# A change to a kernel

A Trainium2 kernel in raw Bass. Each change is traced through the code before it is run; then its result is given, and at the end why.

## The inputs

From the reference program:

~~~python
kernel_name = 'mk_adj_resnorm_d1_adj_r2_4501f5'
~~~

The reference program's inputs, by name, type and shape:

~~~text
x: float32 [8192, 128]
adj: float32 [8192, 8192]
L0_gnn_Wq: float32 [128, 128]
L0_gnn_bq: float32 [128]
L0_gnn_Wk: float32 [128, 128]
L0_gnn_bk: float32 [128]
L0_gnn_Wv: float32 [128, 128]
L0_gnn_bv: float32 [128]
L0_gnn_Ws: float32 [128, 128]
L0_gnn_bs: float32 [128]
L0_gnn_Wb: float32 [384, 1]
~~~

## The kernel

This version passes the check below. Parts that the changes do not touch are left out, as marked.

~~~python
import concourse.bass as bass
from concourse import mybir
from contextlib import ExitStack
F32 = mybir.dt.float32
BF16 = mybir.dt.bfloat16
U32 = mybir.dt.uint32
I32 = mybir.dt.int32
ALU = mybir.AluOpType
ACT = mybir.ActivationFunctionType
AX = mybir.AxisListType.X
P = 128
N = 8192
D = 128
H, C = 4, 32
T = N // P
SCALE = float(C) ** -0.5
EPS = 1e-5
MASKED = -1e30
FLOOR = -1e29
TINY = 1e-30
GROUP = 4
GROUPS = T // GROUP
PARTS = 4
PART = N // PARTS
ADJ_RING = PARTS + 1
SLABS = 16
WORD = N // SLABS
SLABS_A_PART = SLABS // PARTS
LEVELS = 3
CODE = 512
BASE = 127 * CODE
USED = -4.0e7
FIRST_PACK = 7
WINDOWS = [[2, 3], [4, 5, 6, 7]] + [list(range(t, t + 8)) for t in range(8, T, 8)]
WINDOW = 8
SCAN_FROM = WINDOWS[1][0]
LISTED = [0, 74, 61, 57, 49, 42, 40, 38, 34, 35, 34, 28, 33, 30, 28, 28, 28, 27, 26, 23, 23, 23, 24, 22, 22, 24, 23, 21,
          23, 21, 21, 19, 21, 21, 19, 17, 20, 21, 21, 18, 20, 19, 17, 22, 18, 19, 19, 17, 19, 16, 19, 22, 21, 17, 16, 21,
          19, 17, 17, 17, 17, 14, 16, 17]
SLOTS = [0, 74, 61, 39, 49, 31, 27, 23, 35, 25, 23, 21, 19, 17, 16, 14, 28, 19, 17, 15, 14, 13, 12, 10,
         24, 16, 14, 13, 12, 11, 10, 8, 21, 14, 13, 12, 11, 10, 9, 7, 22, 14, 12, 11, 9, 8, 7, 6,
         22, 12, 11, 10, 9, 8, 7, 6, 19, 12, 10, 9, 8, 7, 6, 5]
TOP = 80
MAX_S = 24
RING = 3
RECS = 10
STAGES = 8
REC = 212
LIST_AT = D
NODE_AT = D + TOP
DEGREE_MAX = 1023
GATHER_US = 1.3
SCAN_US = 15.0
LEAD = 4
BEHIND = 4
def chunks(p):
    n = -(-SLOTS[p] // MAX_S)
    return [SLOTS[p] // n + (c < SLOTS[p] % n) for c in range(n)]
def n_chunks(p):
    return len(chunks(p))
UNITS = [(p, c) for p in range(1, T) for c in range(n_chunks(p))]
UNIT_OF = {pc: k for k, pc in enumerate(UNITS)}
SIZES = [chunks(p)[c] for p, c in UNITS]
WINDOW_OF = {t: w for w, tiles in enumerate(WINDOWS) for t in tiles}
def scan_plan():
    at, t, credit = {}, WINDOWS[1][0], 0.0
    for k, (p, c) in enumerate(UNITS):
        credit = min(credit + GATHER_US * (SIZES[k] + (2 if c == 0 else 0)) / SCAN_US, 1.5)
        if credit >= 1 and t < T:
            at[k], t, credit = t, t + 1, credit - 1
    return at
SCAN_AT = scan_plan()
LISTED_AT = {t: k for k, t in SCAN_AT.items()}
KEYS_AT = {LISTED_AT[tiles[-1]]: w for w, tiles in enumerate(WINDOWS) if w > 0}
RANK_AT = {k + 1: w for k, w in KEYS_AT.items()}
PLACE_AT = {k + 2: w for k, w in KEYS_AT.items()}
SCATTER_AT = {min(k + 4, UNIT_OF[WINDOWS[w][0], 0] - 1): w for k, w in KEYS_AT.items()}
def load_plan():
    at = {}
    scattered = {w: k for k, w in SCATTER_AT.items()}
    for p in range(WINDOWS[1][0], T):
        k = max(scattered[WINDOW_OF[p]], UNIT_OF[max(p - LEAD, 1), 0])
        at.setdefault(k, []).append(p)
    return at
LOAD_AT = load_plan()
def multi_upto(p):
    return sum(n_chunks(v) > 1 for v in range(1, p + 1))
def first_slot(p, c):
    return sum(chunks(p)[:c])
def slots_landed(k):
    return 16 * sum(s for j, s in enumerate(SIZES[:k + 1]) if j % RING == k % RING)
def part_no(t, h):
    return PARTS * (t - 1) + h
def list_rounds(t):
    return LISTED[t] // 8 + 1
def list_width(t):
    return max(LISTED[u] for u in WINDOWS[WINDOW_OF[t]]) if t > 1 else LISTED[1]
def rec_loads(p):
    return 16 * ((p - 1) // RECS + 1 if p % RECS else p // RECS)
def gnn_resnorm_kernel(nc, x, adj, Wq, bq, Wk, bk, Wv, bv, Ws, bs, Wb, x_cols, out):
    outer = ExitStack()
    with outer:
        kv_dram = nc.dram_tensor("kv_rows", (N, 2 * D), F32, kind="Internal").ap()
        rec_dram = nc.dram_tensor("node_records", (N, REC), F32, kind="Internal").ap()
        def keep(name, shape, dt):
            return outer.enter_context(nc.sbuf_tensor(name, shape, dt))
        ident = keep("ident", [P, P], F32)
        gate_w = keep("gate_w", [P, 2 * D], F32)
# ... lines 109 to 120 left out
def sparse_tiles(nc, x, adj, Wq, bq, Wk, bk, Wv, bv, Ws, bs, Wb, kv_dram, x_cols, rec_dram, ident, gate_w, eps_col, tile_list,
                 n_dense, w_all, b_row, bk_col, bq_col, ones, out):
    ctx = ExitStack()
    with ctx:
        def sb(name, shape, dt):
            return ctx.enter_context(nc.sbuf_tensor("s_" + name, shape, dt))
        def bank(name, width=512):
            return ctx.enter_context(nc.psum_tensor("s_" + name, [P, width], F32))
        def sem(name):
            return ctx.enter_context(nc.semaphore("s_" + name))
        b_kv = sb("b_kv", [P, 2 * D], F32)
        wb_row = sb("wb_row", [1, 3 * D], F32)
        gw_row = sb("gw_row", [1, 2 * D], F32)
        adj_in = sb("adj_in", [P, ADJ_RING, PART], F32)
# ... lines 135 to 149 left out
        top = sb("top", [P, TOP], F32)
# ... lines 151 to 186 left out
        node_id = sb("node_id", [P, T], U32)
# ... lines 188 to 213 left out
        ps_x = bank("ps_x")
# ... lines 215 to 217 left out
        weights_in = sem("weights_in")
        x_loaded = [sem(f"x_loaded{i}") for i in range(4)]
        consts = sem("consts")
        bias_spread = sem("bias_spread")
        bias_copied = sem("bias_copied")
        gate_summed = sem("gate_summed")
        gate_spread = sem("gate_spread")
        gate_ready = sem("gate_ready")
        places_ready = sem("places_ready")
        bits_ready = sem("bits_ready")
        first_listed = sem("first_listed")
        kv_summed = sem("kv_summed")
        kv_ready = sem("kv_ready")
        kv_stored = [sem(f"kv_stored{i}") for i in range(STAGES)]
        adj_loaded = [sem(f"adj_loaded{i}") for i in range(ADJ_RING)]
        masked = sem("masked")
# ... lines 234 to 269 left out
        POOL_CONSTS = 24 + len(steps) + len(WINDOWS) + (T - 1) + (WINDOW - 1)
        def need(eng, sem, value):
            if value > 0:
                eng.wait_ge(sem, value)
        block = ctx.enter_context(nc.Block())
        @block.sync
        def _(sp):
# ... lines 277 to 282 left out
            for k, w in enumerate((Wq, Ws)):
                sp.dma_start(w_all[:, (2 + k) * D:(3 + k) * D], w).then_inc(weights_in, 16)
            for k, b in enumerate((bq, bs)):
                sp.dma_start(b_row[0:1, (2 + k) * D:(3 + k) * D], b.rearrange("(a c) -> a c", a=1)).then_inc(weights_in, 16)
            sp.dma_start(wb_row[:], Wb.rearrange("c a -> a c")).then_inc(weights_in, 16)
            sp.dma_start(bk_col[:], bk.rearrange("(c a) -> c a", a=1)).then_inc(weights_in, 16)
            sp.dma_start(bq_col[:], bq.rearrange("(c a) -> c a", a=1)).then_inc(weights_in, 16)
            sp.dma_start(rec_in[:, 1, 0:D], x[P:2 * P, :]).then_inc(rec_loaded[1], 16)
            def place_x(w):
                first, n = WINDOWS[w][0], len(WINDOWS[w])
                if w >= 2:
                    sp.wait_ge(scattered[w - 2], 16 * len(WINDOWS[w - 2]))
                sp.dma_start(rec[:, w % 2, 0:n, 0:D], x[first * P:(first + n) * P, :].rearrange("(j p) c -> p j c", p=P)
                             ).then_inc(x_placed[w], 16)
            def load_adj(q):
                t, h = 1 + q // PARTS, q % PARTS
                sp.wait_ge(masked, q - ADJ_RING + 1)
                sp.dma_start(adj_in[:, q % ADJ_RING], adj[t * P:(t + 1) * P, h * PART:(h + 1) * PART]
                             ).then_inc(adj_loaded[q % ADJ_RING], 16)
            def load_record(p):
                sp.wait_ge(scattered[WINDOW_OF[p]], 16 * len(WINDOWS[WINDOW_OF[p]]))
                need(sp, y_stored[p % RECS], 16 * ((p - 1) // RECS))
                sp.dma_start(rec_in[:, p % RECS], rec_dram[p * P:(p + 1) * P, :]).then_inc(rec_loaded[p % RECS], 16)
            for w in range(2):
                place_x(w)
            q = ADJ_RING
            for g in range(GROUPS):
                row = g * GROUP * P
                sp.wait_ge(kv_ready, 2 * (g + 1))
                sp.dma_start(kv_dram[row:row + GROUP * P, :].rearrange("(j p) c -> p j c", p=P),
                             kv_stage[:, g % STAGES]).then_inc(kv_stored[g % STAGES], 16)
                if FIRST_PACK <= g < FIRST_PACK + 2 * PARTS:
                    load_adj(q)
                    q += 1
            while q < PARTS * SCAN_FROM + ADJ_RING:
                load_adj(q)
                q += 1
            for p in WINDOWS[0]:
                load_record(p)
            place_x(2)
            for k in range(len(UNITS)):
                if k in SCATTER_AT and SCATTER_AT[k] + 2 < len(WINDOWS):
                    place_x(SCATTER_AT[k] + 2)
                for p in LOAD_AT.get(k, []):
                    load_record(p)
                if k in SCAN_AT:
                    while q < min(PARTS * (SCAN_AT[k] + 1) + ADJ_RING, PARTS * (T - 1)):
                        load_adj(q)
                        q += 1
            for r in range(RECS):
                sp.wait_ge(y_stored[r], 16 * sum(p % RECS == r for p in range(1, T)))
        @block.gpsimd
        def _(pool):
            nc.gpsimd.memset(ident[:], 0.0).then_inc(consts, 1)
# ... lines 337 to 339 left out
            nc.gpsimd.memset(place_w[:], 1.0).then_inc(consts, 1)
            pool.wait_ge(consts, 5)
            nc.gpsimd.affine_select(out=ident[:], in_=ident[:], compare_op=ALU.not_equal, fill=1.0, base=0,
                                    pattern=[[-1, P]], channel_multiplier=1).then_inc(consts, 1)
            pool.wait_ge(consts, 6)
            nc.gpsimd.iota(words[64:65, :], pattern=[[0, 2], [-1, WORD // 2]], base=WORD // 2 - 1, channel_multiplier=0,
                           allow_small_or_imprecise_dtypes=True).then_inc(consts, 1)
            pool.wait_ge(consts, 7)
            nc.gpsimd.iota(order[:], pattern=[[-1, T]], base=T, channel_multiplier=0,
                           allow_small_or_imprecise_dtypes=True).then_inc(consts, 1)
            pool.wait_ge(consts, 8)
            nc.gpsimd.iota(node_id[:], pattern=[[P, T]], base=0, channel_multiplier=1).then_inc(consts, 1)
            pool.wait_ge(consts, 9)
            nc.gpsimd.iota(node_key[:], pattern=[[-P, T]], base=N - 1, channel_multiplier=-1,
                           allow_small_or_imprecise_dtypes=True).then_inc(consts, 1)
# ... lines 355 to 361 left out
            nc.gpsimd.memset(one_col[:], 1.0).then_inc(consts, 1)
            nc.gpsimd.memset(floor_col[:], float(1 << 24)).then_inc(consts, 1)
            nc.gpsimd.memset(left_over[:, 0:1], 0.0).then_inc(consts, 1)
            nc.gpsimd.memset(not_below[:, 0:1], 0.0).then_inc(consts, 1)
            nc.gpsimd.memset(slot_step[:], 0.0).then_inc(consts, 1)
            nc.gpsimd.memset(rec[:, :, :, D:], 0.0).then_inc(consts, 1)
            for t in range(1, T):
                nc.gpsimd.memset(listed[:, t:t + 1], float(8 * list_rounds(t))).then_inc(consts, 1)
            nc.gpsimd.memset(slot_last[:, 1:2], float(SLOTS[1])).then_inc(consts, 1)
            for tiles in WINDOWS:
                nc.gpsimd.memset(slot_last[:, tiles[0]:tiles[-1] + 1], float(SLOTS[tiles[-1]])).then_inc(consts, 1)
            for k in range(WINDOW - 1):
                nc.gpsimd.memset(rank_edge[:, k:k + 1], float(P * (k + 1))).then_inc(consts, 1)
            pool.wait_ge(consts, 23)
            for tiles, k, step in steps:
                nc.gpsimd.memset(slot_step[:, tiles[0]:tiles[-1] + 1, k:k + 1], float(step)).then_inc(consts, 1)
            pool.wait_ge(consts, POOL_CONSTS)
            last_node = pool.to_reg(N - 1)
            def scatter_records(w):
                pool.wait_ge(x_placed[w], 16)
                pool.wait_ge(spots_ready, w + 1)
                for j, t in enumerate(WINDOWS[w]):
                    nc.gpsimd.indirect_dma_start(
                        out=rec_dram[:, :], out_offset=bass.IndirectOffsetOnAxis(ap=spot[:, t:t + 1], axis=0),
                        in_=rec[:, w % 2, j], in_offset=None,
                        bounds_check=last_node, oob_is_err=False).then_inc(scattered[w], 16)
            def store_rows(p):
                r = p % RECS
                pool.wait_ge(y_ready, p)
                nc.gpsimd.indirect_dma_start(
                    out=out[:, :], out_offset=bass.IndirectOffsetOnAxis(ap=rec_in_u[:, r, NODE_AT:NODE_AT + 1], axis=0),
                    in_=y_out[:, r], in_offset=None,
                    bounds_check=last_node, oob_is_err=False).then_inc(y_stored[r], 16)
            for b in range(STAGES):
                pool.wait_ge(kv_stored[b], 16 * (GROUPS // STAGES))
            pool.wait_ge(first_listed, 1)
            for k, (p, c) in enumerate(UNITS):
                if k == 1:
                    scatter_records(0)
                if k in SCATTER_AT:
                    scatter_records(SCATTER_AT[k])
                if c == 0 and p > 1:
                    pool.wait_ge(rec_loaded[p % RECS], rec_loads(p))
                need(pool, summed, k + 1 - RING)
                for s in range(SIZES[k]):
                    col = LIST_AT + first_slot(p, c) + s
                    nc.gpsimd.indirect_dma_start(
                        out=kv[:, k % RING, s], out_offset=None, in_=kv_dram[:, :],
                        in_offset=bass.IndirectOffsetOnAxis(ap=rec_in_u[:, p % RECS, col:col + 1], axis=0),
                        bounds_check=last_node, oob_is_err=False).then_inc(gathered[k % RING], 16)
                if c == n_chunks(p) - 1 and p > BEHIND:
                    store_rows(p - BEHIND)
            for p in range(T - BEHIND, T):
                store_rows(p)
        @block.tensor
        def _(pe):
            def project_kv(g):
                pe.wait_ge(x_loaded[g // 4], 16)
                for half in range(2):
                    b = 2 * g + half
                    need(pe, kv_ready, b + 1 - 4)
                    for j in range(2):
                        k = g * GROUP + 2 * half + j
                        last = nc.tensor.matmul(ps_kv[b % 4][:, j * 2 * D:(j + 1) * 2 * D], xT[:, k * P:(k + 1) * P],
                                                w_all[:, 0:2 * D], start=True, stop=True)
                    last.then_inc(kv_summed, 1)
            def pack_part(t, h):
                w, k = ps_w[t % 2], part_no(t, h)
                if h == 0:
                    need(pe, words_checked, t - 2)
                    nc.tensor.matmul(w[:], place_w[:], place[:], start=True, stop=False)
                pe.wait_ge(masked, k + 1)
                for s in range(SLABS_A_PART):
                    slab = h * SLABS_A_PART + s
                    last = nc.tensor.matmul(w[:], bit_w[:, SLABS - 1 - slab], mask[:, k % 2, s * WORD:(s + 1) * WORD],
                                            start=False, stop=(slab == SLABS - 1))
                last.then_inc(part_packed, 1)
            def pack_words(t):
                for h in range(PARTS):
                    pack_part(t, h)
            def spread_keys(w):
                n = len(WINDOWS[w])
                pe.wait_ge(diag_ready, w + 1)
                need(pe, ranked, w)
                for b in range(0, n, 4):
                    m = min(n - b, 4)
                    last = nc.tensor.matmul(ps_key[:, b * P:(b + m) * P], ones_sq[:],
                                            diag[:, b:b + m].rearrange("p a c -> p (a c)"), start=True, stop=True)
                last.then_inc(keys_spread, 1)
            def turn_rows(p):
                pe.wait_ge(rec_loaded[p % RECS], rec_loads(p))
                need(pe, xs_ready, p - 1)
                nc.tensor.transpose(ps_x[:, 0:P], rec_in[:, p % RECS, 0:D], ident[:]).then_inc(rows_turned, 1)
            def project_qr(p):
                pe.wait_ge(xs_ready, p)
                need(pe, q_used, p - 2)
                nc.tensor.matmul(ps_q[p % 2][:, 0:2 * D], ones[:], b_row[0:1, 2 * D:4 * D], start=True, stop=False)
                nc.tensor.matmul(ps_q[p % 2][:, 0:2 * D], xs[:, p % 2], w_all[:, 2 * D:4 * D], start=False,
                                 stop=True).then_inc(q_ready, 1)
            pe.wait_ge(consts, 6)
            pe.wait_ge(kv_weights, 16 * 4)
            nc.tensor.matmul(ps_key[:, 0:2 * D], ones[:], b_row[0:1, 0:2 * D], start=True, stop=True).then_inc(bias_spread, 1)
            pe.wait_ge(places_ready, 1)
            pe.wait_ge(bits_ready, 1)
            for g in range(GROUPS):
                if g == 1:
                    pe.wait_ge(bias_copied, 1)
                project_kv(g)
                k = g - FIRST_PACK
                if 0 <= k < PARTS * 2:
                    pack_part(1 + k // PARTS, k % PARTS)
            pe.wait_ge(kv_ready, 2 * GROUPS)
            pe.wait_ge(gate_summed, 1)
            nc.tensor.matmul(ps_x[:, 0:2 * D], ones[:], gw_row[:], start=True, stop=True).then_inc(gate_spread, 1)
            pack_words(3)
            pe.wait_ge(gate_ready, 1)
            turn_rows(1)
            project_qr(1)
            pe.wait_ge(consts, 12)
            spread_keys(0)
            pack_words(4)
            for k, (p, c) in enumerate(UNITS):
                if c == 0 and p + 1 < T:
                    turn_rows(p + 1)
                scan = k in SCAN_AT and SCAN_AT[k] + 1 < T
                if scan:
                    pack_part(SCAN_AT[k] + 1, 0)
                    pack_part(SCAN_AT[k] + 1, 1)
                if c == 0 and p + 1 < T:
                    project_qr(p + 1)
                if scan:
                    pack_part(SCAN_AT[k] + 1, 2)
                    pack_part(SCAN_AT[k] + 1, 3)
                pe.wait_ge(weighted, k + 1)
                for s in range(SIZES[k]):
                    last = nc.tensor.matmul(acc[:, c * D:(c + 1) * D], ident[:], kv[:, k % RING, s, D:2 * D],
                                            start=(s == 0), stop=(s == SIZES[k] - 1))
                last.then_inc(summed, 1)
                if k in RANK_AT:
                    spread_keys(RANK_AT[k])
            pe.wait_ge(over_ready, 1)
            nc.tensor.matmul(ps_x[0:1, 0:T], one_col[:], over[:], start=True, stop=True).then_inc(over_summed, 1)
        @block.scalar
        def _(act):
            act.preload_act_table_set("natural_log_exp_and_others")
            def mask_part(t, h):
                q = part_no(t, h)
                act.wait_ge(adj_loaded[q % ADJ_RING], 16 * (q // ADJ_RING + 1))
                need(act, part_packed, q - 1)
                nc.scalar.activation(mask[:, q % 2], adj_in[:, q % ADJ_RING], ACT.Sign,
                                     accum_out=edges[:, t, h:h + 1]).then_inc(masked, 1)
            def check_words(t):
                act.wait_ge(words_taken, t)
                nc.scalar.activation(word_sign[:], ps_w[t % 2][:], ACT.Sign, bias=floor_col[:],
                                     accum_out=not_below[:, t:t + 1]).then_inc(words_checked, 1)
            def mask_tile(t):
                for h in range(PARTS):
                    mask_part(t, h)
            def rank_window(w):
                n = len(WINDOWS[w])
                act.wait_ge(keys_spread, w + 1)
                for t in WINDOWS[w]:
                    act.drain()
                    last = nc.scalar.activation(signs[:, 0:n * P], ps_key[:, 0:n * P], ACT.Sign, bias=neg_key[:, t:t + 1],
                                                accum_out=ahead[:, t:t + 1])
                last.then_inc(ranked, 1)
            def copy_xs(p):
                act.wait_ge(rows_turned, p)
                need(act, q_ready, p - 2)
                nc.scalar.copy(xs[:, p % 2], ps_x[:, 0:P]).then_inc(xs_ready, 1)
            def copy_r(p):
                act.wait_ge(q_ready, p)
                nc.scalar.copy(o_r[:, p % RING, D:2 * D], ps_q[p % 2][:, D:2 * D]).then_inc(r_copied, 1)
            def exp_chunk(k):
                p, w = UNITS[k][0], SIZES[k] * H
                act.wait_ge(shifted, k + 1)
                nc.scalar.activation(e[p % 2][:, 0:w], sc[:, H:H + w], ACT.Exp, scale=SCALE).then_inc(expd, 1)
            def gate_exp(p):
                r = p % 2
                act.wait_ge(z_ready, p)
                nc.scalar.activation(ez[:, r:r + 1], z[:, r:r + 1], ACT.Exp, scale=-1.0).then_inc(ez_ready, 1)
            def spread_of_y(p):
                r = p % 2
                act.wait_ge(var_ready, p)
                nc.scalar.activation(lnv[:], mv[:, r, 1:2], ACT.Ln, bias=eps_col[:])
                act.drain()
                nc.scalar.activation(rstd[:, r:r + 1], lnv[:], ACT.Exp, scale=-0.5).then_inc(rstd_ready, 1)
            act.wait_ge(x_loaded[0], 16)
            for q in range(ADJ_RING):
                act.dma_start(adj_in[:, q], adj[(1 + q // PARTS) * P:(2 + q // PARTS) * P,
                                                q % PARTS * PART:(q % PARTS + 1) * PART]).then_inc(adj_loaded[q], 16)
            act.wait_ge(consts, 6)
            for s in range(SLABS):
                last = nc.scalar.mul(bit_w[:, s], ident[:], float(CODE << s))
            last.then_inc(bits_ready, 1)
            mask_tile(1)
            act.wait_ge(consts, 19)
            mask_tile(2)
            check_words(1)
            mask_tile(3)
            check_words(2)
            copy_xs(1)
            copy_r(1)
            check_words(3)
            rank_window(0)
            mask_tile(4)
            for k, (p, c) in enumerate(UNITS):
                t = SCAN_AT.get(k, T)
                scan = t + 1 < T
                if scan:
                    mask_part(t + 1, 0)
                    mask_part(t + 1, 1)
                if c == 0 and p + 1 < T:
                    copy_xs(p + 1)
                exp_chunk(k)
                if scan:
# ... lines 578 to 597 left out
        def _(dve):
            def score_chunk(k):
# ... lines 600 to 622 left out
                nc.vector.tensor_tensor(sc_sh, sc_sh, peak[:, r, c].unsqueeze(1).to_broadcast([P, s, H]),
                                        ALU.subtract).then_inc(shifted, 1)
            def weigh_chunk(k):
                p, c = UNITS[k]
                r, b, s = p % 2, k % RING, SIZES[k]
                dve.wait_ge(expd, k + 1)
                v = kv[:, b, 0:s, D:2 * D].rearrange("p s (h c) -> p s h c", h=H)
                e_sh = e[r][:, 0:s * H].rearrange("p (s h) -> p s h", h=H)
                nc.vector.tensor_tensor(v, v, e_sh.unsqueeze(3).to_broadcast([P, s, H, C]), ALU.mult).then_inc(weighted, 1)
                last = nc.vector.tensor_reduce(dens[:, r, c], e[r][:, 0:s * H].rearrange("p (s h) -> p h s", h=H), AX,
                                               ALU.add)
                if c == n_chunks(p) - 1:
                    last.then_inc(q_used, 1)
            def take_words(t):
                w = ps_w[t % 2]
                dve.wait_ge(part_packed, part_no(t, PARTS - 1) + 1)
                nc.vector.max(wtop[:, 0:8], w[:])
                dve.drain()
                for k in range(1, list_rounds(t)):
                    last = nc.vector.match_replace(words[:], wtop[:, 8 * k - 8:8 * k], w[:] if k == 1 else words[:], USED)
                    if k == 1:
                        last.then_inc(words_taken, 1)
                    dve.drain()
                    nc.vector.max(wtop[:, 8 * k:8 * k + 8], words[:])
                    dve.drain()
            def list_edges(t):
                rounds, width = list_rounds(t), list_width(t)
                n = 8 * rounds
                w = WINDOW_OF.get(t)
                slot = rec_in_u[:, 1] if t == 1 else rec_u[:, w % 2, t - WINDOWS[w][0]]
                nc.vector.tensor_copy(wint[:, 0:n], wtop[:, 0:n])
                dve.drain()
                nc.vector.tensor_scalar(wpos[:, 0:n], wint[:, 0:n], CODE - 1, None, ALU.bitwise_and)
                nc.vector.tensor_scalar(whigh[:, 0:n], wint[:, 0:n], 9, None, ALU.arith_shift_right)
                dve.drain()
                nc.vector.tensor_scalar(wlev[:, 0, 0:n], whigh[:, 0:n], 32768.0, None, ALU.add)
                dve.drain()
                for k in range(1, LEVELS):
                    nc.vector.tensor_scalar(whigh[:, 0:n], wlev[:, k - 1, 0:n].bitcast(I32), 0x7F800000, None,
                                            ALU.bitwise_and)
                    dve.drain()
                    nc.vector.tensor_tensor(wlev[:, k, 0:n], wlev[:, k - 1, 0:n], whigh[:, 0:n].bitcast(F32), ALU.subtract)
                    dve.drain()
                nc.vector.tensor_scalar(wexp[:, :, 0:n], wlev[:, :, 0:n].bitcast(I32), 23, None, ALU.logical_shift_right)
                dve.drain()
                nc.vector.tensor_scalar(whigh[:, 0:n], wlev[:, LEVELS - 1, 0:n].bitcast(I32), 0x7F800000, None,
                                        ALU.bitwise_and)
                all_cand = cand[:, 0:LEVELS * n]
                nc.vector.scalar_tensor_tensor(out=all_cand.rearrange("p (l n) -> p l n", l=LEVELS), in0=wexp[:, :, 0:n],
                                               scalar=float(CODE),
                                               in1=wpos[:, 0:n].unsqueeze(1).to_broadcast([P, LEVELS, n]),
                                               op0=ALU.mult, op1=ALU.add)
                dve.drain()
                nc.vector.tensor_tensor_reduce(out=spare[:, 0:n], in0=wlev[:, LEVELS - 1, 0:n], in1=whigh[:, 0:n].bitcast(F32),
                                               scale=1.0, scalar=0.0, op0=ALU.subtract, op1=ALU.max,
                                               accum_out=left_over[:, t:t + 1])
                for k in range(rounds):
                    nc.vector.max(top[:, 8 * k:8 * k + 8], all_cand)
                    dve.drain()
                    if k + 1 < rounds:
                        nc.vector.match_replace(all_cand, top[:, 8 * k:8 * k + 8], all_cand, 0.0)
                        dve.drain()
                if t > 1 and w >= 2 and t == WINDOWS[w][0]:
                    dve.wait_ge(scattered[w - 2], 16 * len(WINDOWS[w - 2]))
                m = min(n, width)
                if m < width:
                    nc.vector.memset(slot[:, LIST_AT + m:LIST_AT + width], float(N))
                last = nc.vector.tensor_scalar(slot[:, LIST_AT:LIST_AT + m], top[:, 0:m], -1.0, float(BASE + N - 1),
                                               ALU.mult, ALU.add)
                if t == 1:
                    nc.vector.tensor_copy(slot[:, NODE_AT:NODE_AT + 1], node_id[:, 1:2])
                    last.then_inc(first_listed, 1)
                nc.vector.tensor_scalar(spare[:, 0:n], top[:, 0:n], float(BASE), 0.0, ALU.is_lt, ALU.add,
                                        accum_out=unused[:, t:t + 1])
            def make_keys(w):
                tiles, n = slice(WINDOWS[w][0], WINDOWS[w][-1] + 1), len(WINDOWS[w])
                dve.drain()
                nc.vector.tensor_reduce(degree[:, tiles], edges[:, tiles], AX, ALU.add)
                dve.drain()
                nc.vector.tensor_scalar(key[:, tiles], degree[:, tiles], float(DEGREE_MAX), float(N), ALU.min, ALU.mult)
                dve.drain()
                nc.vector.tensor_tensor(key[:, tiles], key[:, tiles], node_key[:, tiles], ALU.add)
                dve.drain()
                nc.vector.tensor_scalar(neg_key[:, tiles], key[:, tiles], -1.0, None, ALU.mult)
                nc.vector.tensor_tensor(diag[:, 0:n], ident[:].unsqueeze(1).to_broadcast([P, n, P]),
                                        key[:, tiles].unsqueeze(2).to_broadcast([P, n, P]),
                                        ALU.mult).then_inc(diag_ready, 1)
            def find_spots(w):
                first, n = WINDOWS[w][0], len(WINDOWS[w])
                tiles = slice(first, first + n)
                dve.wait_ge(ranked, w + 1)
                nc.vector.tensor_copy(rec_u[:, w % 2, 0:n, NODE_AT], node_id[:, tiles])
                nc.vector.tensor_scalar(rank[:, tiles], ahead[:, tiles], 0.5, 0.5 * (n * P - 1), ALU.mult, ALU.add)
                nc.vector.tensor_scalar(spot[:, tiles], ahead[:, tiles], 0.5, 0.5 * (n * P - 1) + first * P, ALU.mult,
                                        ALU.add).then_inc(spots_ready, 1)
            def join_chunks(p):
                r, n = p % 2, n_chunks(p)
                dve.drain()
                nc.vector.tensor_reduce(mtop[:], peak[:, r, 0:n].rearrange("p n h -> p h n"), AX, ALU.max)
                dve.drain()
                nc.vector.tensor_tensor(below[:, r, 0:n], peak[:, r, 0:n], mtop[:].unsqueeze(1).to_broadcast([P, n, H]),
                                        ALU.subtract).then_inc(below_ready, 1)
            def attend(p):
                r, o, n = p % 2, p % RING, n_chunks(p)
                sums, total = acc[:, 0:D], dens[:, r, 0]
                dve.drain()
                dve.wait_ge(summed, UNIT_OF[p, n - 1] + 1)
                if n > 1:
                    dve.wait_ge(share_ready, multi_upto(p))
# ... lines 732 to 750 left out
                nc.vector.tensor_tensor_reduce(out=junk[:], in0=o_r[:, o], in1=gate_w[:], scale=1.0, scalar=0.0,
                                               op0=ALU.mult, op1=ALU.add, accum_out=z[:, r:r + 1]).then_inc(z_ready, 1)
                nc.vector.tensor_tensor(diff[:], o_r[:, o, D:2 * D], o_r[:, o, 0:D], ALU.subtract)
                nc.vector.tensor_tensor(base[:], rec_in[:, p % RECS, 0:D], o_r[:, o, 0:D], ALU.add)
# ... lines 755 to 767 left out
            def normalize(p):
                r = p % 2
                dve.wait_ge(rstd_ready, p)
                need(dve, y_stored[p % RECS], 16 * ((p - 1) // RECS))
                nc.vector.tensor_scalar(y_out[:, p % RECS], y[:], mv[:, r, 0:1], rstd[:, r:r + 1], ALU.subtract,
                                        ALU.mult).then_inc(y_ready, 1)
            dve.wait_ge(consts, 7)
            nc.vector.memset(place[0:1, :], -float(1 << 24))
# ... lines 776 to 778 left out
            def add_kv_bias(g):
                need(dve, kv_stored[g % STAGES], 16 * (g // STAGES))
                for half in range(2):
                    b = 2 * g + half
                    dve.wait_ge(kv_summed, b + 1)
                    nc.vector.tensor_tensor(kv_stage[:, g % STAGES, 2 * half:2 * half + 2],
                                            ps_kv[b % 4].rearrange("p (j c) -> p j c", j=2),
                                            b_kv[:].unsqueeze(1).to_broadcast([P, 2, 2 * D]), ALU.add).then_inc(kv_ready, 1)
            dve.wait_ge(bias_spread, 1)
            nc.vector.tensor_copy(b_kv[:], ps_key[:, 0:2 * D]).then_inc(bias_copied, 1)
            dve.drain()
            for g in range(GROUPS):
                add_kv_bias(g)
                if g == FIRST_PACK + PARTS + 1:
                    take_words(1)
                if g == FIRST_PACK + PARTS + 3:
                    dve.wait_ge(consts, POOL_CONSTS)
                    list_edges(1)
            dve.wait_ge(weights_in, 16 * 7)
            nc.vector.tensor_tensor(gw_row[0:1, 0:D], wb_row[0:1, 0:D], wb_row[0:1, 2 * D:3 * D], ALU.add)
            nc.vector.tensor_tensor(gw_row[0:1, D:2 * D], wb_row[0:1, D:2 * D], wb_row[0:1, 2 * D:3 * D],
                                    ALU.subtract).then_inc(gate_summed, 1)
            take_words(2)
            list_edges(2)
            dve.wait_ge(gate_spread, 1)
            nc.vector.tensor_copy(gate_w[:], ps_x[:, 0:2 * D]).then_inc(gate_ready, 1)
            take_words(3)
            list_edges(3)
            make_keys(0)
            find_spots(0)
            for k, (p, c) in enumerate(UNITS):
                score_chunk(k)
                if c == 0 and p > 1:
                    attend(p - 1)
                if k in SCAN_AT:
                    take_words(SCAN_AT[k])
                weigh_chunk(k)
                if c == 0 and p > 1:
                    gate(p - 1)
                if c == 0 and p > 1:
                    normalize(p - 1)
                if k in PLACE_AT:
# ... lines 821 to 865 left out
def dense_tiles(nc, x, adj, kv_dram, x_cols, ident, gate_w, eps_col, tile_list, n_dense, w_all, b_row, bk_col, bq_col, ones,
                out):
    SW = 1024
    SG = N // SW
    EW = 2048
    TW = 512
    TG = N // TW
    ctx = ExitStack()
    with ctx:
        def sb(name, shape, dt):
            return ctx.enter_context(nc.sbuf_tensor(name, shape, dt))
        def ps(name, shape, dt):
            return ctx.enter_context(nc.psum_tensor(name, shape, dt))
        def sem(name):
            return ctx.enter_context(nc.semaphore("d_" + name))
        kT = sb("d_kT", [P, N], F32)
        v_rows = sb("d_v", [P, T, D], F32)
        adj_in = sb("d_adj", [P, N], F32)
# ... lines 884 to 918 left out
        adj_loaded = sem("adj_loaded")
# ... lines 920 to 926 left out
        masked = sem("masked")
# ... lines 928 to 939 left out
        def count(eng):
            return eng.value_load(n_dense[0:1, 0:1], min_val=1, max_val=T)
        def held(eng, sem, value):
            eng.wait_ge(sem, value)
            eng.sem_inc(turn, 1)
        block = ctx.enter_context(nc.Block())
        @block.sync
        def _(sp):
            sp.dma_start(kT[:], x_cols).then_inc(xT_in, 16)
            n = count(sp)
            with sp.Fori(0, n) as i:
                tile = sp.value_load(tile_list[0:1, bass.ds(i, 1)], min_val=0, max_val=T - 1)
                row = sp.snap(tile * P)
                sp.wait_ge(pen_ready, i)
                sp.dma_start(adj_in[:], adj[bass.ds(row, P), :]).then_inc(adj_loaded, 16)
                sp.wait_ge(y_ready, i)
                sp.dma_start(x_in[:], x[bass.ds(row, P), :]).then_inc(rows_loaded, 16)
# ... lines 957 to 961 left out
        def _(pe):
# ... lines 963 to 970 left out
            with pe.Fori(0, n) as i:
# ... lines 972 to 979 left out
                def scores(h):
                    for g in range(SG):
                        pe.wait_ge(masked, H * SG * i + (h * SG + g - 1)) if h * SG + g >= 2 else None
                        for k in range(SW // 512):
                            col = g * SW + k * 512
                            last = nc.tensor.matmul(ps_s[g % 2][:, k * 512:(k + 1) * 512], qT[h * C:(h + 1) * C, :],
                                                    kT[h * C:(h + 1) * C, col:col + 512], start=True, stop=True)
                        last.then_inc(scored, 1)
                scores(0)
                for h in range(H):
# ... lines 990 to 993 left out
                    for g in range(TG + 1):
                        step = TG * (H * i + h) + g
                        if g < TG:
                            pe.wait_ge(expd, (N // EW) * (H * i + h) + g * TW // EW + 1)
                            for k in range(TW // P):
                                col = g * TW + k * P
                                last = nc.tensor.transpose(ps_w[g % 2][:, k * P:(k + 1) * P],
                                                           sc[:, h % 2, col:col + P], ident[:])
                            last.then_inc(turned, 1)
                        if g > 0:
                            pe.wait_ge(wT_ready, step)
                            for k in range(TW // P):
                                b = (g - 1) * (TW // P) + k
                                last = nc.tensor.matmul(ps_o[:, h * C:(h + 1) * C],
                                                        wT[:, (g - 1) % 2, k * P:(k + 1) * P],
                                                        v_rows[:, b, h * C:(h + 1) * C], start=(b == 0),
                                                        stop=(b == T - 1))
                            last.then_inc(summed, 1)
                pe.wait_ge(z_ready, i + 1)
                pe.sem_inc(turn, 1)
        @block.scalar
        def _(act):
            act.preload_act_table_set("natural_log_exp_and_others")
            act.wait_ge(adj_loaded, 16)
            act.dma_start(v_rows[:], kv_dram[:, D:2 * D].rearrange("(b p) c -> p b c", p=P)).then_inc(v_in, 16)
            for g in range(N // 512):
# ... lines 1020 to 1049 left out
        def _(dve):
            n = count(dve)
            with dve.Fori(0, n) as i:
                dve.wait_ge(adj_loaded, 16 * i + 16)
                nc.vector.tensor_scalar(pen[:], adj_in[:], 0.0, MASKED, ALU.is_equal, ALU.mult).then_inc(pen_ready, 1)
                dve.drain()
                for h in range(H):
                    for g in range(SG):
# ... lines 1058 to 1060 left out
                        nc.vector.tensor_tensor_reduce(
                            out=sc[:, h % 2, g * SW:(g + 1) * SW], in0=ps_s[g % 2][:], in1=pen[:, g * SW:(g + 1) * SW],
                            scale=1.0, scalar=FLOOR, op0=ALU.add, op1=ALU.max,
                            accum_out=gmax[:, h, g:g + 1]).then_inc(masked, 1)
                    dve.drain()
                    nc.vector.tensor_reduce(z[:], gmax[:, h], AX, ALU.max)
                    dve.drain()
                    nc.vector.tensor_scalar(shift[:, h:h + 1], z[:], -SCALE, None, ALU.mult).then_inc(shift_ready, 1)
                dve.wait_ge(expd, (N // EW) * H * (i + 1))
                nc.vector.tensor_reduce(den[:], dsum[:], AX, ALU.add)
# ... lines 1071 to 1084 left out
                nc.vector.tensor_tensor_reduce(out=junk[:], in0=o_r[:], in1=gate_w[:], scale=1.0, scalar=0.0,
                                               op0=ALU.mult, op1=ALU.add, accum_out=z[:]).then_inc(z_ready, 1)
                nc.vector.tensor_tensor(diff[:], o_r[:, D:2 * D], o_r[:, 0:D], ALU.subtract)
                nc.vector.tensor_tensor(base[:], x_in[:], o_r[:, 0:D], ALU.add)
# ... lines 1089 to 1100 left out
                dve.wait_ge(y_stored, 16 * i)
                nc.vector.tensor_scalar(y_out[:], y[:], mv[:, 0:1], rstd[:], ALU.subtract, ALU.mult).then_inc(y_ready, 1)
_INS = ['x', 'adj', 'L0_gnn_Wq', 'L0_gnn_bq', 'L0_gnn_Wk', 'L0_gnn_bk', 'L0_gnn_Wv', 'L0_gnn_bv', 'L0_gnn_Ws',
        'L0_gnn_bs', 'L0_gnn_Wb']
def kernel(**inputs):
# ... lines 1106 to 1111 left out
    for name in _INS:
        a = _np.ascontiguousarray(inputs[name])
        arrays[f"in_{name}"] = a
        args.append(nc.dram_tensor(f"in_{name}", a.shape, _mybir.dt.from_np(a.dtype), kind="ExternalInput").ap())
    cols = _np.ascontiguousarray(inputs['x'].T)
    arrays["in_x_cols"] = cols
    args.append(nc.dram_tensor("in_x_cols", cols.shape, _mybir.dt.from_np(cols.dtype), kind="ExternalInput").ap())
    args.append(nc.dram_tensor("out_rows", (8192, 128), _mybir.dt.float32, kind="ExternalOutput").ap())
# ... lines 1120 to 1123 left out
~~~

## The check

Each version is built for the chip and then run in the instruction-level simulator with its race detector on. The run must end, and the outputs must be finite and agree with the reference within bounds. A version can fail by a data race, a semaphore race, a deadlock, NaN or inf, wrong values, a read of memory that it has not written, or a refusal by the build. The simulator fills memory that was never written with NaN and refuses most reads of bytes that still belong to an earlier tile.

## Change 1, to the kernel above

~~~diff
--- before.py
+++ after.py
@@ -30,7 +30,7 @@
 CODE = 512
 BASE = 127 * CODE
 USED = -4.0e7
-FIRST_PACK = 7
+FIRST_PACK = 9
 WINDOWS = [[2, 3], [4, 5, 6, 7]] + [list(range(t, t + 8)) for t in range(8, T, 8)]
 WINDOW = 8
 SCAN_FROM = WINDOWS[1][0]
@@ -74,7 +74,15 @@
 KEYS_AT = {LISTED_AT[tiles[-1]]: w for w, tiles in enumerate(WINDOWS) if w > 0}
 RANK_AT = {k + 1: w for k, w in KEYS_AT.items()}
 PLACE_AT = {k + 2: w for k, w in KEYS_AT.items()}
-SCATTER_AT = {min(k + 4, UNIT_OF[WINDOWS[w][0], 0] - 1): w for k, w in KEYS_AT.items()}
+def scatter_plan():
+    at = {2: 0}
+    for k, w in KEYS_AT.items():
+        last = UNIT_OF[WINDOWS[w][0], 0] - (1 if w == 1 else 2)
+        if w + 2 < len(WINDOWS):
+            last = min(last, LISTED_AT[WINDOWS[w + 2][0]] - 1)
+        at[min(k + 6, last)] = w
+    return at
+SCATTER_AT = scatter_plan()
 def load_plan():
     at = {}
     scattered = {w: k for k, w in SCATTER_AT.items()}
@@ -296,7 +304,7 @@
                              ).then_inc(x_placed[w], 16)
             def load_adj(q):
                 t, h = 1 + q // PARTS, q % PARTS
-                sp.wait_ge(masked, q - ADJ_RING + 1)
+                need(sp, masked, q - ADJ_RING + 1)
                 sp.dma_start(adj_in[:, q % ADJ_RING], adj[t * P:(t + 1) * P, h * PART:(h + 1) * PART]
                              ).then_inc(adj_loaded[q % ADJ_RING], 16)
             def load_record(p):
@@ -305,15 +313,12 @@
                 sp.dma_start(rec_in[:, p % RECS], rec_dram[p * P:(p + 1) * P, :]).then_inc(rec_loaded[p % RECS], 16)
             for w in range(2):
                 place_x(w)
-            q = ADJ_RING
+            q = PARTS
             for g in range(GROUPS):
                 row = g * GROUP * P
                 sp.wait_ge(kv_ready, 2 * (g + 1))
                 sp.dma_start(kv_dram[row:row + GROUP * P, :].rearrange("(j p) c -> p j c", p=P),
                              kv_stage[:, g % STAGES]).then_inc(kv_stored[g % STAGES], 16)
-                if FIRST_PACK <= g < FIRST_PACK + 2 * PARTS:
-                    load_adj(q)
-                    q += 1
             while q < PARTS * SCAN_FROM + ADJ_RING:
                 load_adj(q)
                 q += 1
@@ -321,7 +326,7 @@
                 load_record(p)
             place_x(2)
             for k in range(len(UNITS)):
-                if k in SCATTER_AT and SCATTER_AT[k] + 2 < len(WINDOWS):
+                if k in SCATTER_AT and 2 < SCATTER_AT[k] + 2 < len(WINDOWS):
                     place_x(SCATTER_AT[k] + 2)
                 for p in LOAD_AT.get(k, []):
                     load_record(p)
@@ -394,12 +399,11 @@
                     bounds_check=last_node, oob_is_err=False).then_inc(y_stored[r], 16)
             for b in range(STAGES):
                 pool.wait_ge(kv_stored[b], 16 * (GROUPS // STAGES))
-            pool.wait_ge(first_listed, 1)
             for k, (p, c) in enumerate(UNITS):
-                if k == 1:
-                    scatter_records(0)
                 if k in SCATTER_AT:
                     scatter_records(SCATTER_AT[k])
+                if p == 1:
+                    pool.wait_ge(first_listed, c + 1)
                 if c == 0 and p > 1:
                     pool.wait_ge(rec_loaded[p % RECS], rec_loads(p))
                 need(pool, summed, k + 1 - RING)
@@ -468,15 +472,16 @@
                     pe.wait_ge(bias_copied, 1)
                 project_kv(g)
                 k = g - FIRST_PACK
-                if 0 <= k < PARTS * 2:
-                    pack_part(1 + k // PARTS, k % PARTS)
-            pe.wait_ge(kv_ready, 2 * GROUPS)
+                if 0 <= k < PARTS:
+                    pack_part(1, k)
             pe.wait_ge(gate_summed, 1)
             nc.tensor.matmul(ps_x[:, 0:2 * D], ones[:], gw_row[:], start=True, stop=True).then_inc(gate_spread, 1)
-            pack_words(3)
             pe.wait_ge(gate_ready, 1)
             turn_rows(1)
+            pe.wait_ge(kv_ready, 2 * GROUPS)
             project_qr(1)
+            pack_words(2)
+            pack_words(3)
             pe.wait_ge(consts, 12)
             spread_keys(0)
             pack_words(4)
@@ -547,21 +552,21 @@
                 act.drain()
                 nc.scalar.activation(rstd[:, r:r + 1], lnv[:], ACT.Exp, scale=-0.5).then_inc(rstd_ready, 1)
             act.wait_ge(x_loaded[0], 16)
-            for q in range(ADJ_RING):
-                act.dma_start(adj_in[:, q], adj[(1 + q // PARTS) * P:(2 + q // PARTS) * P,
-                                                q % PARTS * PART:(q % PARTS + 1) * PART]).then_inc(adj_loaded[q], 16)
+            for q in range(PARTS):
+                act.dma_start(adj_in[:, q], adj[P:2 * P, q * PART:(q + 1) * PART]).then_inc(adj_loaded[q], 16)
             act.wait_ge(consts, 6)
             for s in range(SLABS):
                 last = nc.scalar.mul(bit_w[:, s], ident[:], float(CODE << s))
             last.then_inc(bits_ready, 1)
             mask_tile(1)
             act.wait_ge(consts, 19)
+            copy_xs(1)
+            copy_r(1)
+            check_words(1)
             mask_tile(2)
-            check_words(1)
             mask_tile(3)
             check_words(2)
-            copy_xs(1)
-            copy_r(1)
+            act.drain()
             check_words(3)
             rank_window(0)
             mask_tile(4)
@@ -676,9 +681,18 @@
                 nc.vector.tensor_tensor_reduce(out=spare[:, 0:n], in0=wlev[:, LEVELS - 1, 0:n], in1=whigh[:, 0:n].bitcast(F32),
                                                scale=1.0, scalar=0.0, op0=ALU.subtract, op1=ALU.max,
                                                accum_out=left_over[:, t:t + 1])
+                def write_rows(first, end):
+                    return nc.vector.tensor_scalar(slot[:, LIST_AT + first:LIST_AT + end], top[:, first:end], -1.0,
+                                            float(BASE + N - 1), ALU.mult, ALU.add)
+                done = 0
+                if t == 1:
+                    nc.vector.tensor_copy(slot[:, NODE_AT:NODE_AT + 1], node_id[:, 1:2])
                 for k in range(rounds):
                     nc.vector.max(top[:, 8 * k:8 * k + 8], all_cand)
                     dve.drain()
+                    if t == 1 and done < n_chunks(1) and first_slot(1, done + 1) <= 8 * k + 8:
+                        write_rows(first_slot(1, done), first_slot(1, done + 1)).then_inc(first_listed, 1)
+                        done += 1
                     if k + 1 < rounds:
                         nc.vector.match_replace(all_cand, top[:, 8 * k:8 * k + 8], all_cand, 0.0)
                         dve.drain()
@@ -687,11 +701,8 @@
                 m = min(n, width)
                 if m < width:
                     nc.vector.memset(slot[:, LIST_AT + m:LIST_AT + width], float(N))
-                last = nc.vector.tensor_scalar(slot[:, LIST_AT:LIST_AT + m], top[:, 0:m], -1.0, float(BASE + N - 1),
-                                               ALU.mult, ALU.add)
-                if t == 1:
-                    nc.vector.tensor_copy(slot[:, NODE_AT:NODE_AT + 1], node_id[:, 1:2])
-                    last.then_inc(first_listed, 1)
+                if t > 1:
+                    write_rows(0, m)
                 nc.vector.tensor_scalar(spare[:, 0:n], top[:, 0:n], float(BASE), 0.0, ALU.is_lt, ALU.add,
                                         accum_out=unused[:, t:t + 1])
             def make_keys(w):
@@ -789,19 +800,18 @@
             dve.drain()
             for g in range(GROUPS):
                 add_kv_bias(g)
-                if g == FIRST_PACK + PARTS + 1:
-                    take_words(1)
-                if g == FIRST_PACK + PARTS + 3:
-                    dve.wait_ge(consts, POOL_CONSTS)
-                    list_edges(1)
-            dve.wait_ge(weights_in, 16 * 7)
-            nc.vector.tensor_tensor(gw_row[0:1, 0:D], wb_row[0:1, 0:D], wb_row[0:1, 2 * D:3 * D], ALU.add)
-            nc.vector.tensor_tensor(gw_row[0:1, D:2 * D], wb_row[0:1, D:2 * D], wb_row[0:1, 2 * D:3 * D],
-                                    ALU.subtract).then_inc(gate_summed, 1)
+                if g == 8:
+                    dve.wait_ge(weights_in, 16 * 7)
+                    nc.vector.tensor_tensor(gw_row[0:1, 0:D], wb_row[0:1, 0:D], wb_row[0:1, 2 * D:3 * D], ALU.add)
+                    nc.vector.tensor_tensor(gw_row[0:1, D:2 * D], wb_row[0:1, D:2 * D], wb_row[0:1, 2 * D:3 * D],
+                                            ALU.subtract).then_inc(gate_summed, 1)
+            take_words(1)
+            dve.wait_ge(gate_spread, 1)
+            nc.vector.tensor_copy(gate_w[:], ps_x[:, 0:2 * D]).then_inc(gate_ready, 1)
+            dve.wait_ge(consts, POOL_CONSTS)
+            list_edges(1)
             take_words(2)
             list_edges(2)
-            dve.wait_ge(gate_spread, 1)
-            nc.vector.tensor_copy(gate_w[:], ps_x[:, 0:2 * D]).then_inc(gate_ready, 1)
             take_words(3)
             list_edges(3)
             make_keys(0)
~~~

### Trace

1. Hunks in order.
   - `FIRST_PACK` goes 7 to 9.
   - `SCATTER_AT` comes from `scatter_plan()`, with `k + 6` and the key `{2: 0}`.
   - `load_adj` waits through `need`.
   - The SP group loop loses its loads, and `q` starts at `PARTS`.
   - `place_x` gets a `2 <` guard.
   - Pool waits `first_listed` per chunk and scatters window 0 at k=2.
   - PE moves `pack_words(2)`, `pack_words(3)` and the `kv_ready` wait.
   - ACT issues 4 loads instead of 5, moves `copy_xs(1)`/`copy_r(1)`, and adds a drain.
   - `list_edges(1)` writes its rows in pieces.
   - DVE moves the gate sums, `take_words(1)` and `list_edges(1)`.

2. First packs. PE packs tile 1 at g=9..12 into `ps_w[1]`. `mask_part(1,2)` waits part_packed 1 and `mask_part(1,3)` waits 2, and both arrive at g=9 and g=10. Does SP starve tile 2? `load_adj(4)` calls `need` with value 0, which is skipped. `load_adj(5)` waits masked 1, and tile 1 is masked without it. The slots are 4, 0, 1, 2, and the wait in `mask_part` for q=5 is 32, matching the second load of slot 0. This supply is sound.

3. Gate and start order. `gate_summed` is raised at g=8 after `weights_in` 112, and seven DMAs of 16 are issued. PE writes `ps_x`, DVE copies it after `take_words(1)`, and `turn_rows(1)` follows `gate_ready`. ACT `copy_xs(1)` needs only that chain. `project_qr(1)` comes after kv_ready 128. `pack_words(3)` waits words_checked 1, and ACT gives that before `mask_tile(2)`. `check_words(2)` needs words_taken 2, which needs part_packed 8, and tile 2 is masked before it. No cycle appears here. The two adjacent writes of `word_sign` have a drain between them.

4. Pieces of tile 1's list. 74 slots give chunks 19, 19, 18, 18 with edges 19, 38, 56, 74. Rounds k=2 (24), 4 (40), 6 (56) and 9 (80) write them, so four increments occur. Each write follows a drain after `max`. Pool waits 1, 2, 3, 4 and reads only columns already written. The node column is written before the rounds and `POOL_CONSTS` has been waited for. That is covered.

5. Scatter of window 0 at k=2. Pool passes k=0 and k=1 without a `summed` wait, since `need` gets -2 and -1. `spots_ready` 1 comes from `find_spots(0)` before the DVE unit loop. So `load_record(2)` is served and PE can pass unit 0.

6. Numbers for the other windows. Chunk counts are p=1: 4 (units 0-3), p=2: 3 (units 4-6), p=3: 39 slots, 2 (units 7, 8), p=4: 3 (units 9-11). Thus `UNIT_OF[4,0]` = 9.
   - In `scan_plan`, unit 0 gives 1.3*21/15 = 1.82, capped at 1.5, so tile 4 is listed and 0.5 is left.
   - Units 1 to 8 have 19, 18, 18, 23, 20, 20, 22, 19. Each adds above 1, so each lists a tile: 5, 6, 7, 8, 9, 10, 11, 12.
   - `LISTED_AT[7]` = 3, so `KEYS_AT[3]` = 1. `LISTED_AT[16]` = 12.

7. Key for window 1. `last` = 9 - 1 = 8, then min(8, 12 - 1) = 8, then min(3 + 6, 8) = 8. The former value was min(7, 8) = 7. `load_plan` then puts record 4 at max(8, 0) = 8, one unit later. Does anyone need record 4 before SP reaches its unit 8?

8. PE at unit 7 has (p, c) = (3, 0), so it runs `turn_rows(4)` first: `pe.wait_ge(rec_loaded[4], 16)`. Only `load_record(4)` is printed as raising it, at SP's k=8. At that point PE has not yet issued `pack_part(12, 0)`, and part_packed stands at 44 (tiles 1 to 11).

9. SP at k=7 has `SCAN_AT[7]` = 11. It runs `while q < min(4*12 + 5, ...)`, so q goes 49, 50, 51, 52. The wait is masked ≥ q - 4: 45, 46, 47, 48. Can `masked` reach 47?
   - ACT at unit 7 has t + 1 = 12. `mask_part(12,0)` is q=44 and needs part_packed 43, which holds, so masked is 45.
   - `mask_part(12,1)` needs 44, which holds, so masked is 46.
   - Next comes `copy_xs(4)`, which waits rows_turned 4 from the stalled `turn_rows(4)`.
   - Parts 2 and 3 come later; q=46 would in any case need part_packed 45, from `pack_part(12,0)`, behind the same PE wait.

10. Can another agent break the ring? Pool can reach unit 8: it needs summed 6, and PE has summed 7 units. It scatters window 1, since DVE `find_spots(1)` is due at unit 5. The data are then in `rec_dram`, but SP alone loads record 4 and it stands at q=51. The cycle is PE `rec_loaded[4]` → SP masked 47 → ACT `copy_xs(4)` → PE `turn_rows(4)`. Under the former key 7, `load_record(4)` stood before the adjacency loop of k=7, so the ring did not exist.

11. Remaining windows, briefly. Window 2 has last = `UNIT_OF[8,0]` - 2 = 15 against 17 from k + 6, so key 15. PE needs record 8 at unit 16, and SP reaches unit 15 having waited only on masks of units below it. That holds, and the two-unit margin is what window 1 lacks. Keys 2, 8 and 15 do not collide.

12. Left-out lines of the ACT loop and the keys' place in DVE do not alter the ring, since the printed `need(act, part_packed, q - 1)` and PE order suffice. No race or unwritten read was found before it. Forecast: the kernel stops in unit 7, on every schedule, with PE, SP and ACT waiting on each other.

Verdict before the run: it deadlocks (chance of passing: 3 in 100).

### Result

The version deadlocked.

~~~text
DeadlockException: Deadlock detected!
simulate(): machine quiescent with 8 timeline(s) still parked — deadlock:
  Core 0: SP waits for ACT, ACT waits for PE, PE waits for SP.
  The program has branches, so an instruction said to be still to come may never run.
  Core 0: SP is stuck at I-202 (DMACopy, kernel.py:308): s_masked (Sem130) is 46 and must be >= 47. ACT I-5729 (Activation, kernel.py:516) would add 1, but comes 4 instructions after I-5723, where ACT is stuck; 205 more instructions would add to it.
  Core 0: ACT is stuck at I-5723 (EventSemaphore, just before kernel.py:536): s_rows_turned (Sem169) is 3 and must be >= 4. PE I-2905 (Matmult, kernel.py:458) would add 1, but comes 1 instruction after I-2904, where PE is stuck; 59 more instructions would add to it.
  Core 0: PE is stuck at I-2904 (EventSemaphore, just before kernel.py:458): s_rec_loaded4 (Sem160) is 0 and must be >= 16. SP I-208 (DMACopy, kernel.py:313) would add 16, but comes 3 instructions after I-202, where SP is stuck; 5 more instructions would add to it.
  Core 0: PL is stuck at I-1172 (EventSemaphore, just before kernel.py:412): s_rec_loaded4 (Sem160) is 0 and must be >= 16. SP I-208 (DMACopy, kernel.py:313) would add 16, but comes 3 instructions after I-202, where SP is stuck; 5 more instructions would add to it.
  Core 0: DVE is stuck at I-8420 (TensorTensor, kernel.py:636): s_expd (Sem175) is 7 and must be >= 8. ACT I-5726 (Activation, kernel.py:543) would add 1, but comes 2 instructions after I-5723, where ACT
~~~

## Trying a fix

Steps 7 to 10 found it: `s_masked` 46 under 47, `s_rows_turned` 3 under 4 and `s_rec_loaded4` 0 under 16 are step 10's ring. Record 4 must be loaded by SP's unit 7, so the margin `1 if w == 1` in `scatter_plan` has to become 2.

~~~diff
--- before.py
+++ after.py
@@ -78,5 +78,5 @@
     at = {2: 0}
     for k, w in KEYS_AT.items():
-        last = UNIT_OF[WINDOWS[w][0], 0] - (1 if w == 1 else 2)
+        last = UNIT_OF[WINDOWS[w][0], 0] - 2
         if w + 2 < len(WINDOWS):
             last = min(last, LISTED_AT[WINDOWS[w + 2][0]] - 1)
~~~

Window 1 gets key 7, so `load_record(4)` precedes the unit 7 adjacency loop. Its `spots_ready` 2 is due at unit 5, and SP's unit 6 loads need only masked 44. Windows 2 to 8 keep keys 15, 25, 33, 41, 49, 57 and 66, each before the `turn_rows` of its first record. The remaining risk is a fault after unit 7 in parts the first run never reached; the recount of keys makes that modest. Chance of passing: 88 in 100.

The patched version passed the check.

The run confirms the cure: `load_record(4)` returns to unit 7, ahead of that unit's adjacency loads. It was not run on a chip. No order is added beyond the need. Window 1 gives up its later scatter; the rest of the change stays. The forecast's "`spots_ready` 2 is due at unit 5" guesses at left-out lines under `PLACE_AT`. The 2 is enough for window 1 because tile 3 has no more than two chunks; with three, `UNIT_OF[4, 0] - 2` would be unit 8, after `turn_rows(4)` at unit 7.

## Why change 1 failed

The printed code runs each queue in order, so a load must stand before any wait in its own queue that depends on the load's consumer. PE asks for record p at the first unit of tile p - 1, through `turn_rows(p + 1)`, not at tile p's own first unit. Before the change `min(k + 4, UNIT_OF[4, 0] - 1)` gave 7, and `k + 4` alone protected window 1, as the other bound was already 8. The code's ring of semaphore waits would hang a chip too (not run).

The trace in hindsight. The forecast was right. Steps 7 to 10 decided it. Step 8 is false in "Only `load_record(4)` is printed as raising it": records 14, 24, 34, 44 and 54 use the same semaphore, the message's "5 more instructions"; they come after the stall, so the ring stands. Step 3 is false in "kv_ready 128": `GROUPS` is 64 // 4 = 16, so the wait is for 2 * 16 = 32; the order it describes is right. Step 11 is false in "having waited only on masks of units below it": SP also waits on `kv_ready` and, in `place_x` and `load_record`, on `scattered`. Its key 15 for window 2 is right, and the patched version keeps it. The pass also settles the doubts closed in steps 2 to 5 for the simulator. Step 12 noted the left-out ACT lines, which the message does not contradict.

To carry over. When a plan constant moves a load later in one queue, compare its new unit with the first unit where any other queue waits for it, including prefetches such as `turn_rows(p + 1)`. Then check whether waits earlier in the loading queue depend on that consumer.
